# A change to a kernel

A Trainium2 kernel in Tile for eight cores. Each change is traced through the code before it is run; then its result is given, and at the end why.

## The inputs

From the reference program:

~~~python
kernel_name = 'mk_flamingo_gated_d1_seqx_r8_65349a'
~~~

The reference program's inputs, by name, type and shape, before any split over the cores:

~~~text
x: bfloat16 [32, 128, 128]
ctx_1024: bfloat16 [32, 128, 128]
mask_BxS2_ff0: bfloat16 [32, 128]
g_xattn: bfloat16 [1]
g_ffn: bfloat16 [1]
L0_xattn_wq: bfloat16 [128, 128]
L0_xattn_bq: bfloat16 [128]
L0_xattn_wk: bfloat16 [128, 128]
L0_xattn_bk: bfloat16 [128]
L0_xattn_wv: bfloat16 [128, 128]
L0_xattn_bv: bfloat16 [128]
L0_xattn_wo: bfloat16 [128, 128]
L0_xattn_bo: bfloat16 [128]
L0_ffn_gate_w: bfloat16 [128, 8]
L0_ffn_w1: bfloat16 [8, 128, 512]
L0_ffn_w3: bfloat16 [8, 128, 512]
L0_ffn_w2: bfloat16 [8, 512, 128]
~~~

## The kernel

This version passes the check below.

~~~python
from contextlib import ExitStack
import numpy as np
import ml_dtypes
import concourse.bass as bass
from concourse import mybir
from concourse.libnrt import PhysicalAddress, get_dma_mask_from_physical, logical_to_physical_core_id
AX = ("core_a", "core_b", "hbm")
BF = mybir.dt.bfloat16
F32 = mybir.dt.float32
U32 = mybir.dt.uint32
ALU = mybir.AluOpType
ACT = mybir.ActivationFunctionType
NB, S, D, H, DK, E, F = 4, 128, 128, 16, 8, 8, 512
NC = F // 128
def input_shard_spec():
    return {"x": (AX, None, None), "ctx_1024": (AX, None, None), "mask_BxS2_ff0": (AX, None)}
def send_mask(src, dst):
    full = get_dma_mask_from_physical(src, dst)
    engines = [i for i in range(16) if full >> i & 1]
    if len(engines) > 8:
        engines = engines[::2]
    return sum(1 << i for i in engines)
def constants():
    i = np.arange(128)
    window = (np.abs(i[:, None] - i[None, :]) <= 32) | (i[:, None] < 16) | (i[None, :] < 16)
    neg = np.where(window, 0.0, -1e30)
    cb = np.concatenate([np.eye(128), neg, window], 1).astype(ml_dtypes.bfloat16)
    hm = ((i[:, None] // 8) % 4 == np.arange(4)[None, :]).astype(np.float32)
    io = np.tile(np.arange(8, dtype=np.float32), (128, 1))
    hb = (i[:, None] // 8 == np.arange(16)[None, :]).astype(np.float32)
    nf = (i[:, None] > 0).astype(np.float32)
    cf = np.concatenate([np.eye(128, dtype=np.float32), hm, io, hb, nf], 1).astype(np.float32)
    return cb, cf
class Plan:
    TABLE = 1.3
    def __init__(self, slots, hop=0.19):
        self.ops, self.slots, self.hop, self.log, self.done = [], slots, hop, [], set()
    def op(self, key, eng, us, deps, fn, acq=(), rel=(), lead=0.0, tab=None):
        self.ops.append((key, eng, us, tuple(deps), fn, tuple(acq), tuple(rel), lead, tab))
    def run(self, start):
        end, free, table = dict(start), {}, "E"
        pools = {t: [0.0] * n for t, n in self.slots.items()}
        users, need, ready = {}, {}, []
        for i, o in enumerate(self.ops):
            need[i] = sum(d not in end for d in o[3])
            for d in o[3]:
                users.setdefault(d, []).append(i)
            if not need[i]:
                ready.append(i)
        data = {i: max([end[d] + self.hop for d in self.ops[i][3]] + [0.0]) for i in ready}
        while ready:
            best = None
            for i in ready:
                key, eng, us, deps, fn, acq, rel, lead, tab = self.ops[i]
                t0 = max(free.get(eng, 0.0), data[i])
                if eng == "X":
                    t0 = data[i]
                if acq:
                    if len(pools[acq[0]]) < len(acq):
                        continue
                    t0 = max(t0, sorted(pools[acq[0]])[len(acq) - 1] + self.hop)
                rank = t0 - lead + (self.TABLE if tab and tab != table else 0.0)
                if best is None or (rank, i) < best[:2]:
                    best = (rank, i, t0)
            _, i, t0 = best
            ready.remove(i)
            key, eng, us, deps, fn, acq, rel, lead, tab = self.ops[i]
            if tab and tab != table:
                table, us = tab, us + self.TABLE
            for t in acq:
                pools[t].remove(min(pools[t]))
            if eng == "X":
                for e in "AV":
                    free[e] = max(free.get(e, 0.0), t0) + us
                end[key] = max(free["A"], free["V"])
            else:
                end[key] = free[eng] = t0 + us
            for t in rel:
                pools[t].append(end[key])
            for j in users.get(key, ()):
                need[j] -= 1
                if not need[j]:
                    ready.append(j)
                    data[j] = max(end[d] + self.hop for d in self.ops[j][3])
            self.log.append((t0, us, eng, key))
            fn()
            self.done.add(key)
        return end
def kernel(tc, ins, outs):
    nc = tc.nc
    out = outs[0]
    ov = out.rearrange("(r b) t d -> b t r d", b=NB)
    cb_np, cf_np = constants()
    cb_d, cf_d = nc.inline_tensor(cb_np, name="const_bf"), nc.inline_tensor(cf_np, name="const_f32")
    V, A, P, T, SP = nc.vector, nc.scalar, nc.gpsimd, nc.tensor, nc.sync
    with (
        tc.sbuf_pool(name="const", bufs=1) as cst,
        tc.sbuf_pool(name="work", bufs=16) as wk,
        tc.sbuf_pool(name="safe", bufs=1) as sf,
        tc.psum_pool(name="big", bufs=5) as pbig,
        tc.psum_pool(name="misc", bufs=3) as pmisc,
    ):
        def sb(shape, dt, name):
            return cst.tile(shape, dt, name=name)
        X = [sb([128, 2, D], BF, f"X{h}") for h in range(2)]
        C = sb([128, NB, D], BF, "C")
        IDB, MW, CF = sb([128, 128], BF, "IDB"), sb([128, 256], BF, "MW"), sb([128, 157], F32, "CF")
        NEG, WIN = MW[:, 0:128], MW[:, 128:256]
        WQ, WK, WV, WO = (sb([128, 128], BF, n) for n in ("WQ", "WK", "WV", "WO"))
        GW, MK = sb([128, 8], BF, "GW"), sb([128, NB], BF, "MK")
        BQ, BK, BV = (sb([128, 1], BF, n) for n in ("BQ", "BK", "BV"))
        BO, GG = sb([1, 128], BF, "BO"), sb([128, 2], BF, "GG")
        W1, W3 = sb([128, E, F], BF, "W1"), sb([128, E, F], BF, "W3")
        W2 = sb([128, E, NC, D], BF, "W2")
        BIG = sb([128, 1], F32, "BIG")
        HALF, ONES, warm = sb([128, 2], F32, "HALF"), sb([1, 128], BF, "ONES"), sb([128, 2], F32, "warm")
        V.memset(HALF[:], -0.5)
        V.memset(ONES[:], 1.0)
        V.memset(BIG[:], 1e9)
        V.memset(warm[:], 1.0)
        xv = ins["x"].rearrange("b t d -> t b d")
        SP.dma_start(out=X[0][:], in_=xv[:, 0:2])
        A.dma_start(out=C[:], in_=ins["ctx_1024"].rearrange("b t d -> t b d"))
        P.dma_start(out=BK[:], in_=ins["L0_xattn_bk"][:].unsqueeze(1))
        SP.dma_start(out=IDB[:], in_=cb_d[:, 0:128])
        A.dma_start(out=WK[:], in_=ins["L0_xattn_wk"][:])
        SP.dma_start(out=X[1][:], in_=xv[:, 2:4])
        P.dma_start(out=BQ[:], in_=ins["L0_xattn_bq"][:].unsqueeze(1))
        SP.dma_start(out=WQ[:], in_=ins["L0_xattn_wq"][:])
        SP.dma_start(out=MW[:], in_=cb_d[:, 128:384])
        P.dma_start(out=GG[:, 0:1], in_=ins["g_xattn"][:].unsqueeze(0).broadcast_to([128, 1]))
        P.dma_start(out=GG[:, 1:2], in_=ins["g_ffn"][:].unsqueeze(0).broadcast_to([128, 1]))
        P.tensor_tensor(warm[:], warm[:], HALF[:], ALU.pow)
        SP.dma_start(out=CF[:], in_=cf_d[:])
        SP.dma_start(out=WV[:], in_=ins["L0_xattn_wv"][:])
        SP.dma_start(out=MK[:], in_=ins["mask_BxS2_ff0"].rearrange("b s -> s b"))
        SP.dma_start(out=BV[:], in_=ins["L0_xattn_bv"][:].unsqueeze(1))
        SP.dma_start(out=WO[:], in_=ins["L0_xattn_wo"][:])
        SP.dma_start(out=BO[:], in_=ins["L0_xattn_bo"][:].unsqueeze(0))
        SP.dma_start(out=GW[:], in_=ins["L0_ffn_gate_w"][:])
        for lo in range(0, E, 2):
            es = slice(lo, lo + 2)
            SP.dma_start(out=W1[:, es], in_=ins["L0_ffn_w1"][es].rearrange("e d f -> d e f"))
            SP.dma_start(out=W3[:, es], in_=ins["L0_ffn_w3"][es].rearrange("e d f -> d e f"))
            SP.dma_start(out=W2[:, es], in_=ins["L0_ffn_w2"][es].rearrange("e (p c) d -> p e c d", c=NC))
        IDF, HM, IOT, HB, NF = CF[:, 0:128], CF[:, 128:132], CF[:, 132:140], CF[:, 140:156], CF[:, 156:157]
        G = [sb([128, 8, D], BF, f"G{b}") for b in range(NB)]
        A.activation(warm[:], HALF[:], ACT.Exp)
        for b in range(NB):
            V.memset(G[b][:], 0.0)
        CT, XT = sb([128, NB, 128], BF, "CT"), sb([128, NB, 128], BF, "XT")
        KT, QT = sb([128, NB, 128], BF, "KT"), sb([128, NB, 128], BF, "QT")
        QX, VX = sb([128, NB, 4, 128], BF, "QX"), sb([128, NB, H, DK + 1], BF, "VX")
        XN, VR = sb([128, NB, D], BF, "XN"), sb([128, NB, 128], BF, "VR")
        st, mv, rs = sb([128, NB, 6], F32, "st"), sb([128, NB, 2], F32, "mv"), sb([128, NB], F32, "rs")
        TG, EM, TGH = sb([128, 2], F32, "TG"), sb([128, NB], F32, "EM"), sb([128, 1], F32, "TGH")
        X1, BVB = sb([128, NB, D], F32, "XRES"), sb([128, 128], BF, "BVB")
        BR, WOF, GWF = sb([128, 128], F32, "BR"), sb([128, 128], F32, "WOF"), sb([128, 8], F32, "GWF")
        BQF = sb([128, 1], F32, "BQF")
        RD = sb([128, NB, H], F32, "RD")
        ACC, ACC2 = sb([128, NB, D], F32, "ACC"), sb([128, NB, D], F32, "ACC2")
        NT, GWT = sb([128, NB, 128], BF, "NT"), sb([128, NB, E], F32, "GWT")
        PT = [sb([128, 4, 4, 128], BF, f"PT{b}") for b in range(NB)]
        R = sb([128, NB, D], BF, "R")
        OA = [sb([128, H, DK], F32, f"OA{b}") for b in range(NB)]
        kmax, qmax, bound = sb([128, 1], F32, "kmax"), sb([128, 2], F32, "qmax"), sb([128, 1], F32, "bound")
        mok, mba, mbb = (sb([128, NB], F32, n) for n in ("mok", "mba", "mbb"))
        fits, fit = sb([1, 20], F32, "fits"), sb([1, 1], mybir.dt.int32, "fit")
        SCALE, SAFE = float(1.0 / np.sqrt(DK)), 75.0
        t = {}
        plan = Plan({"b": 5, "m": 3})
        op = plan.op
        def rstd(dst, var):
            P.tensor_scalar(dst, var, 1e-5, None, ALU.add)
            P.tensor_tensor(dst, dst, HALF[:, 0:dst.shape[1]], ALU.pow)
        def psum(key, pool, tag, shape, dt=F32):
            t[key] = pool.tile(shape, dt, name=key.rstrip("0123456789_"), tag=tag)
            return t[key]
        def bn(h):
            for b in (2 * h, 2 * h + 1):
                V.bn_stats(st[:, b], X[h][:, b - 2 * h])
            for b in (2 * h, 2 * h + 1):
                V.bn_aggr(mv[:, b], st[:, b])
        def xn(h):
            for b in (2 * h, 2 * h + 1):
                V.tensor_scalar(XN[:, b], X[h][:, b - 2 * h], mv[:, b, 0:1], rs[:, b:b + 1], ALU.subtract, ALU.mult)
        def xt(h):
            p = psum(f"xt{h}", pmisc, "m", [128, 2, 128], BF)
            for b in (2 * h, 2 * h + 1):
                T.transpose(p[:, b - 2 * h], XN[:, b], IDB[:])
        def qx(h):
            hb = slice(2 * h, 2 * h + 2)
            for v in range(4):
                V.tensor_scalar(QX[:, hb, v], QT[:, hb], HM[:, v:v + 1], None, ALU.mult)
        def qbias(h, hb):
            if h == 0:
                A.activation(QT[:, hb], t["q0"][:], ACT.Identity, bias=BQ[:])
            else:
                V.tensor_scalar(QT[:, hb], t["q1"][:], BQF[:], None, ALU.add)
        def ct():
            p = psum("ct", pmisc, "m", [128, NB, 128], BF)
            for b in range(NB):
                T.transpose(p[:, b], C[:, b], IDB[:])
        def vmm():
            p = psum("v", pbig, "b", [128, NB, 128])
            for b in range(NB):
                T.matmul(p[:, b], CT[:, b], WV[:], start=True, stop=True)
        def vx():
            V.tensor_tensor(VX[:, :, :, 0:DK], t["v"][:].rearrange("p b (h k) -> p b h k", h=H),
                            EM[:].unsqueeze(2).unsqueeze(3).broadcast_to([128, NB, H, DK]), ALU.mult)
        def brow():
            p = psum("br", pmisc, "m", [128, 128])
            T.matmul(p[:], BVB[:], WO[:], start=True, stop=False)
            T.matmul(p[:], ONES[:], BO[:], start=False, stop=True)
        op("BQF", "P", 0.12, ["bq"], lambda: P.tensor_copy(BQF[:], BQ[:]))
        op("bn0", "V", 0.62, ["x0"], lambda: bn(0), lead=0.5)
        op("rs0", "P", 0.95, ["bn0"], lambda: rstd(rs[:, 0:2], mv[:, 0:2, 1]))
        op("ct", "T", 0.43, ["c"], ct, ["m"], lead=0.3)
        op("CT", "V", 0.35, ["ct"], lambda: V.tensor_copy(CT[:], t["ct"][:]), (), ["m"], lead=0.2)
        op("k", "T", 0.45, ["CT", "wk"], lambda: T.matmul(psum("k", pbig, "b", [128, NB, 128])[:], WK[:], CT[:], start=True, stop=True), ["b"], lead=0.3)
        op("KT", "A", 0.57, ["k", "bk"], lambda: A.activation(KT[:], t["k"][:], ACT.Identity, bias=BK[:]), (), ["b"], lead=0.3)
        op("bn1", "V", 0.62, ["x1"], lambda: bn(1))
        op("xn0", "V", 0.45, ["rs0"], lambda: xn(0), lead=0.4)
        op("rs1", "P", 0.95, ["bn1"], lambda: rstd(rs[:, 2:4], mv[:, 2:4, 1]))
        for h in range(2):
            hb = slice(2 * h, 2 * h + 2)
            if h == 1:
                op("xn1", "V", 0.45, ["rs1"], lambda: xn(1), lead=0.3)
            op(f"xt{h}", "T", 0.25, [f"xn{h}"], lambda h=h: xt(h), ["m"], lead=0.4)
            op(f"XT{h}", "V", 0.2, [f"xt{h}"], lambda h=h, hb=hb: V.tensor_copy(XT[:, hb], t[f"xt{h}"][:]), (), ["m"], lead=0.4)
            op(f"q{h}", "T", 0.25, [f"XT{h}", "wq"], lambda h=h, hb=hb: T.matmul(psum(f"q{h}", pbig, "b", [128, 2, 128])[:], WQ[:], XT[:, hb], start=True, stop=True), ["b"], lead=0.4)
            op(f"QT{h}", "AV"[h], 0.36, [f"q{h}", "BQF" if h else "bq"], lambda h=h, hb=hb: qbias(h, hb), (), ["b"], lead=0.3)
            op(f"qx{h}", "V", 0.8, [f"QT{h}", "cf"], lambda h=h: qx(h), lead=0.4)
        X_ = mybir.AxisListType.X
        def mask_bad():
            P.tensor_scalar(mba[:], MK[:], -20.0, None, ALU.is_ge)
            P.tensor_scalar(mbb[:], MK[:], 9.0, None, ALU.is_le)
            P.tensor_tensor(mba[:], mba[:], mbb[:], ALU.mult)
            P.tensor_scalar(mbb[:], MK[:], -1000.0, NF, ALU.is_le, ALU.mult)
            P.tensor_tensor(mba[:], mba[:], mbb[:], ALU.add)
            P.tensor_scalar(mok[:], mba[:], -1.0, 1.0, ALU.mult, ALU.add)
        def bounds():
            p = psum("row", pmisc, "m", [1, 20])
            T.matmul(p[:, 0:16], bound[:], HB, start=True, stop=True)
            T.matmul(p[:, 16:20], BIG[:], mok[:], start=True, stop=True)
        op("mbad", "P", 1.2, ["mk", "cf"], mask_bad)
        op("kmax", "V", 0.6, ["KT"], lambda: V.reduce_max(kmax[:], KT[:].rearrange("p b t -> p (b t)"), X_, apply_absolute_value=True))
        for h in range(2):
            op(f"qmax{h}", "V", 0.34, [f"QT{h}"], lambda h=h: V.reduce_max(
                qmax[:, h:h + 1], QT[:, 2 * h:2 * h + 2].rearrange("p b t -> p (b t)"), X_, apply_absolute_value=True))
        op("bound", "V", 0.2, ["kmax", "qmax0", "qmax1"], lambda: V.scalar_tensor_tensor(
            bound[:], qmax[:, 0:1], qmax[:, 1:2], kmax[:], ALU.max, ALU.mult), lead=0.4)
        op("row", "T", 0.2, ["bound", "mbad"], bounds, ["m"], lead=0.4)
        op("fits", "V", 0.08, ["row"], lambda: V.tensor_scalar(fits[:], t["row"][:], SAFE / SCALE, None, ALU.is_le), (), ["m"], lead=0.4)
        op("fit", "V", 0.08, ["fits"], lambda: V.tensor_reduce(fit[:], fits[:], X_, ALU.min), lead=0.4)
        def safe_attention():
            def stile(name, shape, dt=F32):
                return sf.tile(shape, dt, name=name)
            kd, qd, vd = (tc.dram_tile([NB, 128, 128], BF, name=n) for n in ("safe_k", "safe_q", "safe_v"))
            A.dma_start(out=kd.rearrange("b c s -> c b s"), in_=KT[:])
            A.dma_start(out=qd.rearrange("b c s -> c b s"), in_=QT[:])
            A.dma_start(out=vd.rearrange("b s c -> s b c"), in_=VR[:])
            for b in range(NB):
                mk, qn = stile("s_mk", [128, 128], BF), stile("s_qn", [128, 128], BF)
                A.dma_start(out=mk[:], in_=ins["mask_BxS2_ff0"][b:b + 1].broadcast_to([128, 128]))
                A.dma_start(out=qn[:], in_=qd[b].rearrange("c s -> s c"))
                qs, add = stile("s_q", [128, H, DK]), stile("s_add", [128, 128])
                V.tensor_scalar(qs[:].rearrange("p h k -> p (h k)"), qn[:], SCALE, None, ALU.mult)
                V.scalar_tensor_tensor(add[:], NEG, 3.3e8, mk[:], ALU.mult, ALU.add)
                for u in range(2):
                    hs, cs = slice(8 * u, 8 * u + 8), slice(64 * u, 64 * u + 64)
                    kb = stile("s_kv", [128, 64, 128], BF)
                    A.dma_start(out=kb[:], in_=kd[b, cs].unsqueeze(0).broadcast_to([128, 64, 128]))
                    pr, s, o = stile("s_pr", [128, 8192]), stile("s_s", [128, 8, 128]), stile("s_o", [128, 8, DK])
                    mx, dn = stile("s_mx", [128, 8]), stile("s_dn", [128, 8])
                    ps = pr[:].rearrange("p (h s k) -> p h s k", h=8, s=128)
                    pv = pr[:].rearrange("p (h k s) -> p h k s", h=8, s=128)
                    V.tensor_tensor(ps, kb[:].rearrange("p (h k) s -> p h s k", h=8),
                                    qs[:, hs].unsqueeze(2).broadcast_to([128, 8, 128, DK]), ALU.mult)
                    V.tensor_reduce(s[:], ps, X_, ALU.add)
                    V.tensor_tensor(s[:], s[:], add[:].unsqueeze(1).broadcast_to([128, 8, 128]), ALU.add)
                    V.reduce_max(mx[:], s[:], X_)
                    V.tensor_tensor(s[:], s[:], mx[:].unsqueeze(2).broadcast_to([128, 8, 128]), ALU.subtract)
                    A.activation(s[:], s[:], ACT.Exp)
                    V.tensor_reduce(dn[:], s[:], X_, ALU.add)
                    V.reciprocal(dn[:], dn[:])
                    vb = stile("s_kv", [128, 128, 64], BF)
                    A.dma_start(out=vb[:], in_=vd[b, :, cs].unsqueeze(0).broadcast_to([128, 128, 64]))
                    V.tensor_tensor(pv, vb[:].rearrange("p s (h k) -> p h k s", h=8),
                                    s[:].unsqueeze(2).broadcast_to([128, 8, DK, 128]), ALU.mult)
                    V.tensor_reduce(o[:], pv, X_, ALU.add)
                    dst = OA[b][:, hs] if f"O{b}" in plan.done else VX[:, b, hs, 0:DK]
                    V.tensor_tensor(dst, o[:], dn[:].unsqueeze(2).broadcast_to([128, 8, DK]), ALU.mult)
        def guard():
            ok = nc.values_load(fit[0:1, 0:1], engines=(mybir.EngineType.Activation, mybir.EngineType.DVE, mybir.EngineType.SP))
            with tc.If(ok == 0, preferred_fallthrough_block=False):
                safe_attention()
                V.tensor_scalar(NEG, IDF, 1e30, -1e30, ALU.mult, ALU.add)
                V.memset(QX[:], 0.0)
                V.memset(VX[:, :, :, DK], 1.0)
                for b in range(NB):
                    for g in range(4):
                        if f"O{b}" in plan.done:
                            continue
                        if f"exp{b}{g}" in plan.done:
                            V.tensor_copy(PT[b][:, g], IDB[:].unsqueeze(1).broadcast_to([128, 4, 128]))
                        elif f"mask{b}{g}" in plan.done:
                            V.tensor_copy(t[f"s{b}_{g}"][:], NEG.unsqueeze(1).broadcast_to([128, 4, 128]))
        op("guard", "X", 0.4, ["fit", "O0", "VR", "VX", "VX1", "qx1"], guard)
        def smask(b, g):
            T.matmul(psum(f"s{b}_{g}", pbig, "b", [128, 4, 128])[:], IDB[:], NEG.unsqueeze(1).broadcast_to([128, 4, 128]), start=True, stop=False)
        def scores(b, gs):
            for g in gs:
                rows = slice(32 * g, 32 * g + 32)
                T.matmul(t[f"s{b}_{g}"][:], KT[rows, b], QX[rows, b], start=False, stop=True)
        def attn_ops(b):
            for h in range(2):
                gs = (2 * h, 2 * h + 1)
                for g in gs:
                    op(f"mask{b}{g}", "T", 0.43 if b == 0 else 0.25, ["neg"], lambda g=g: smask(b, g), ["b"])
                op(f"s{'ab'[h]}{b}", "T", 0.5 if b == 0 else 0.35, [f"mask{b}{g}" for g in gs] + [f"qx{b // 2}", "KT"],
                   lambda gs=gs: scores(b, gs), lead=0.5)
            for g in range(4):
                op(f"exp{b}{g}", "A", 0.48, [f"s{'aabb'[g]}{b}"], lambda g=g: A.activation(PT[b][:, g], t[f"s{b}_{g}"][:], ACT.Exp, scale=SCALE), (), ["b"], 0.2, "E")
        def attend_ops(b):
            w = {}
            def pv():
                fp = psum(f"fp{b}", pmisc, "m", [128, 512])
                w["o"] = fp[:, 0:144].rearrange("p (h k) -> p h k", h=H)
                w["ot"], w["w"], w["n"], w["l"] = fp[:, 144:272], fp[:, 272:400], fp[:, 0:128], fp[:, 400:408]
                for h in range(H):
                    T.matmul(w["o"][:, h], PT[b][:, h // 4, h % 4], VX[:, b, h], start=True, stop=True)
            def tile(n, shape, dt=F32):
                w[n] = wk.tile(shape, dt, name=n)
                return w[n][:]
            k = f"exp{b}3"
            def seq(name, eng, us, fn, extra=(), acq=(), rel=()):
                nonlocal k
                op(f"{name}{b}", eng, us, [k, *extra], fn, acq, rel, lead=0.3 - 0.03 * b)
                k = f"{name}{b}"
            seq("pv", "T", 0.42, pv, (["guard"] if b else []) + ["VX", "VX1", f"exp{b}0", f"exp{b}1", f"exp{b}2"], ["m"])
            seq("rd", "V", 0.17, lambda: V.reciprocal(RD[:, b], w["o"][:, :, DK]))
            seq("O", "V", 0.2, lambda: V.tensor_tensor(OA[b][:], w["o"][:, :, 0:DK], RD[:, b].unsqueeze(2).broadcast_to([128, H, DK]), ALU.mult))
            seq("ot", "T", 0.13, lambda: T.transpose(w["ot"], OA[b][:].rearrange("p h k -> p (h k)"), IDF), ["guard"])
            seq("OT", "V", 0.2, lambda: V.tensor_copy(tile("OT", [128, 128]), w["ot"]))
            seq("wo", "T", 0.26, lambda: T.matmul(w["w"], w["OT"][:], WOF[:], start=True, stop=True), ["WOF"])
            seq("x2", "V", 0.27, lambda: V.scalar_tensor_tensor(ACC[:, b], w["w"], TG[:, 0:1], X1[:, b], ALU.mult, ALU.add), ["X1"])
            seq("st", "V", 0.2, lambda: V.bn_stats(tile("st2", [128, 6]), ACC[:, b]))
            seq("mv", "V", 0.08, lambda: V.bn_aggr(tile("mv2", [128, 2]), w["st2"][:]))
            seq("r2", "P", 0.8, lambda: rstd(tile("rs2", [128, 1]), w["mv2"][:, 1:2]))
            seq("N2", "V", 0.26, lambda: V.tensor_scalar(tile("N2", [128, 128]), ACC[:, b], w["mv2"][:, 0:1], w["rs2"][:], ALU.subtract, ALU.mult))
            seq("n", "T", 0.13, lambda: T.transpose(w["n"], w["N2"][:], IDF))
            seq("NT", "V", 0.2, lambda: V.tensor_copy(NT[:, b], w["n"]))
            seq("NTF", "A", 0.17, lambda: A.copy(tile("NTF", [128, 128]), w["n"]))
            seq("l", "T", 0.15, lambda: T.matmul(w["l"], w["NTF"][:], GWF[:], start=True, stop=True), ["WOF"])
            seq("lg", "V", 0.08, lambda: V.tensor_copy(tile("lg", [128, 8]), w["l"]), (), (), ["m"])
            seq("top", "V", 0.08, lambda: V.max(tile("top", [128, 8]), w["lg"][:]))
            op(f"dl{b}", "P", 0.15, [k], lambda: P.tensor_tensor(tile("dl", [128, 1]), w["top"][:, 0:1], w["top"][:, 1:2], ALU.subtract))
            seq("idx", "V", 0.08, lambda: V.max_index(tile("idx", [128, 8], U32), w["top"][:], w["lg"][:]))
            seq("idf", "P", 0.13, lambda: P.tensor_copy(tile("idf", [128, 2]), w["idx"][:, 0:2]))
            op(f"th{b}", "A", 0.1, [f"dl{b}"], lambda: A.activation(tile("th", [128, 1]), w["dl"][:], ACT.Tanh, scale=0.5))
            def weights():
                ww = tile("ww", [128, 2])
                P.tensor_scalar(ww[:, 0:1], w["th"][:], 1.0, TGH[:], ALU.add, ALU.mult)
                P.tensor_tensor(ww[:, 1:2], TG[:, 1:2], ww[:, 0:1], ALU.subtract)
                P.tensor_scalar(tile("g0", [128, 8]), IOT, w["idf"][:, 0:1], ww[:, 0:1], ALU.is_equal, ALU.mult)
                P.tensor_scalar(tile("g1", [128, 8]), IOT, w["idf"][:, 1:2], ww[:, 1:2], ALU.is_equal, ALU.mult)
                P.tensor_tensor(GWT[:, b], w["g0"][:], w["g1"][:], ALU.add)
            seq("gw", "P", 1.35, weights, [f"th{b}", "TGH"])
        attn_ops(0)
        op("EM", "A", 0.1, ["mk"], lambda: A.activation(EM[:], MK[:], ACT.Exp), tab="E")
        op("TG", "A", 0.1, ["gg"], lambda: A.activation(TG[:], GG[:], ACT.Tanh))
        op("v", "T", 0.3, ["CT", "wv"], vmm, ["b"])
        op("VR", "A", 0.57, ["v"], lambda: A.copy(VR[:], t["v"][:]))
        op("VX", "V", 0.61, ["VR", "EM"], vx, (), ["b"])
        op("VX1", "P", 0.3, ["EM"], lambda: P.tensor_copy(VX[:, :, :, DK], EM[:].unsqueeze(2).broadcast_to([128, NB, H])))
        attn_ops(1)
        op("BVB", "P", 0.23, ["wo"], lambda: P.tensor_copy(BVB[:], BV[:].broadcast_to([128, 128])))
        op("WOF", "P", 0.4, ["wo", "gw"], lambda: (P.tensor_copy(WOF[:], WO[:]), P.tensor_copy(GWF[:], GW[:])))
        op("TGH", "P", 0.2, ["TG"], lambda: P.tensor_scalar(TGH[:], TG[:, 1:2], 0.5, None, ALU.mult))
        op("br", "T", 0.25, ["BVB"], brow, ["m"])
        op("BR", "V", 0.26, ["br", "TG"], lambda: V.tensor_scalar(BR[:], t["br"][:], TG[:, 0:1], None, ALU.mult), (), ["m"])
        op("X1", "P", 1.3, ["BR"], lambda: [P.tensor_tensor(X1[:, 2 * h:2 * h + 2], X[h][:], BR[:].unsqueeze(1).broadcast_to([128, 2, 128]), ALU.add) for h in range(2)])
        attend_ops(0)
        attn_ops(2)
        attend_ops(1)
        attn_ops(3)
        attend_ops(2)
        attend_ops(3)
        def expert_ops(b, e):
            w = {}
            w1v = W1[:, e].rearrange("d (p c) -> d c p", c=NC)
            w3v = W3[:, e].rearrange("d (p c) -> d c p", c=NC)
            def hmm(name, wv):
                w[name] = pbig.tile([128, NC, 128], F32, name=name, tag="b")
                for c in range(NC):
                    T.matmul(w[name][:, c], wv[:, c], NT[:, b], start=True, stop=True)
            def silu():
                w["sl"] = wk.tile([128, NC, 128], BF, name="sl")
                A.activation(w["sl"][:], w["h1"][:], ACT.Silu)
            def hh():
                w["hh"] = wk.tile([128, NC, 128], BF, name="hh")
                V.tensor_tensor(w["hh"][:], w["h3"][:], w["sl"][:], ALU.mult)
            def ymm():
                w["y"] = pmisc.tile([128, 128], F32, name="y", tag="m")
                for c in range(NC):
                    T.matmul(w["y"][:], w["hh"][:, c], W2[:, e, c], start=(c == 0), stop=(c == NC - 1))
            n = f"{b}{e}"
            op(f"h1{n}", "T", 0.27, [f"NT{b}", f"w1{e // 2}"], lambda: hmm("h1", w1v), ["b"], lead=0.0)
            op(f"h3{n}", "T", 0.27, [f"h1{n}", f"w3{e // 2}"], lambda: hmm("h3", w3v), ["b"], lead=0.0)
            op(f"sl{n}", "A", 0.48, [f"h1{n}"], silu, (), ["b"], 0.0, "S")
            op(f"hh{n}", "V", 0.6, [f"h3{n}", f"sl{n}"], hh, (), ["b"])
            op(f"y{n}", "T", 0.27, [f"hh{n}", f"w2{e // 2}"], ymm, ["m"])
            gw = GWT[:, b, e:e + 1]
            if e in (0, 2):
                op(f"z{n}", "V", 0.26, [f"y{n}", f"gw{b}"], lambda: V.scalar_tensor_tensor(ACC[:, b], w["y"][:], gw, ACC[:, b], ALU.mult, ALU.add), (), ["m"])
            elif e == 7:
                op(f"z{n}", "V", 0.26, [f"y{n}", f"S{b}"], lambda: V.scalar_tensor_tensor(R[:, b], w["y"][:], gw, ACC[:, b], ALU.mult, ALU.add), (), ["m"])
            else:
                def scaled():
                    w["ya"] = wk.tile([128, 128], F32, name="ya") if e > 1 else None
                    A.activation(w["ya"][:] if e > 1 else ACC2[:, b], w["y"][:], ACT.Copy, scale=gw)
                op(f"z{n}", "A", 0.25, [f"y{n}", f"gw{b}"], scaled, (), ["m"])
                if e > 1:
                    op(f"a{n}", "P", 0.41, [f"z{n}", f"z{b}1"], lambda: P.tensor_tensor(ACC2[:, b], ACC2[:, b], w["ya"][:], ALU.add))
            if e == 6:
                op(f"S{b}", "P", 0.41, [f"a{b}3", f"a{b}4", f"a{b}5", f"a{n}", f"z{b}0", f"z{b}2"], lambda: P.tensor_tensor(ACC[:, b], ACC[:, b], ACC2[:, b], ALU.add))
        with ExitStack() as stack:
            cc = None
            def open_collective():
                nonlocal cc
                cc = stack.enter_context(tc.collective(replica_groups=[list(range(8))], shared_outs=[g[:] for g in G], sems=NB))
            def send(b):
                for arm in tc.SwitchCoreId([mybir.EngineType.Pool]):
                    rank = arm.logical % 8
                    if rank == 0:
                        cc.wait_entry_barrier(synchronizes=[G[b][:]])
                        cc.wait_inc(cc.sems[b], 7 * 8, acquire=[G[b][:]])
                    else:
                        root = logical_to_physical_core_id(arm.logical - rank, arm.node_id_4, trn_type="TRN2")
                        pa = PhysicalAddress.from_phys(root, node_id=arm.node_id_4)
                        cc.remote_dma(G[b][:, rank, :], R[:, b], remote_sem=cc.sems[b], pid=pa.pnc,
                                      routing_id=pa.rid, dma_engine_mask=send_mask(arm.pa.phys, root))
                SP.dma_start(out=ov[b][:, 0], in_=R[:, b])
                SP.dma_start(out=ov[b][:, 1:8], in_=G[b][:, 1:8])
            for b in range(NB):
                for e in range(E):
                    expert_ops(b, e)
                op(f"send{b}", "P", 1.0, [f"z{b}7", "coll"], lambda b=b: send(b))
            op("coll", "P", 0.6, ["X1"], open_collective)
            eng = mybir.EngineType
            stack.enter_context(tc.manual_schedule(engines={eng.PE, eng.Activation, eng.DVE, eng.Pool}))
            arrive = {"x0": 2.43, "c": 3.37, "x1": 3.9, "wk": 3.6, "bk": 3.6, "wq": 4.2, "neg": 4.5, "bq": 4.3, "cf": 4.9,
                      "wv": 5.2, "mk": 5.7, "wo": 6.4, "gg": 5.7, "gw": 7.1}
            for i in range(12):
                arrive[("w1", "w3", "w2")[i % 3] + str(i // 3)] = 8.0 + 0.78 * i
            plan.run(arrive)
~~~

## The check

Each version is built for the chip and then run in the instruction-level simulator with its race detector on. The run must end, and the outputs must be finite and agree with the reference within bounds. A version can fail by a data race, a semaphore race, a deadlock, NaN or inf, wrong values, a read of memory that it has not written, or a refusal by the build. The simulator fills memory that was never written with NaN and refuses most reads of bytes that still belong to an earlier tile. Tile gives a tile its slot at its first write; tiles of one tag take their slots in the order in which the code first writes them, while other ready work may be reordered; a deadlock over slots is found when the kernel is built.

## Change 1, to the kernel above

~~~diff
--- before.py
+++ after.py
@@ -144,10 +144,12 @@
             SP.dma_start(out=W3[:, es], in_=ins["L0_ffn_w3"][es].rearrange("e d f -> d e f"))
             SP.dma_start(out=W2[:, es], in_=ins["L0_ffn_w2"][es].rearrange("e (p c) d -> p e c d", c=NC))
         IDF, HM, IOT, HB, NF = CF[:, 0:128], CF[:, 128:132], CF[:, 132:140], CF[:, 140:156], CF[:, 156:157]
-        G = [sb([128, 8, D], BF, f"G{b}") for b in range(NB)]
+        G = [tc.dram_tile([7, 128, D], BF, name=f"G{b}") for b in range(NB)]
         A.activation(warm[:], HALF[:], ACT.Exp)
-        for b in range(NB):
-            V.memset(G[b][:], 0.0)
+        Z = sb([128, 7 * D], BF, "Z")
+        V.memset(Z[:], 0.0)
+        for g in G:
+            SP.dma_start(out=g.rearrange("r t d -> (r t d)").rearrange("(p f) -> p f", p=128), in_=Z[:])
         CT, XT = sb([128, NB, 128], BF, "CT"), sb([128, NB, 128], BF, "XT")
         KT, QT = sb([128, NB, 128], BF, "KT"), sb([128, NB, 128], BF, "QT")
         QX, VX = sb([128, NB, 4, 128], BF, "QX"), sb([128, NB, H, DK + 1], BF, "VX")
@@ -429,29 +431,29 @@
             cc = None
             def open_collective():
                 nonlocal cc
-                cc = stack.enter_context(tc.collective(replica_groups=[list(range(8))], shared_outs=[g[:] for g in G], sems=NB))
+                cc = stack.enter_context(tc.collective(replica_groups=[list(range(8))], shared_outs=G, sems=NB))
             def send(b):
                 for arm in tc.SwitchCoreId([mybir.EngineType.Pool]):
                     rank = arm.logical % 8
                     if rank == 0:
-                        cc.wait_entry_barrier(synchronizes=[G[b][:]])
-                        cc.wait_inc(cc.sems[b], 7 * 8, acquire=[G[b][:]])
+                        cc.wait_entry_barrier(synchronizes=[G[b]])
+                        cc.wait_inc(cc.sems[b], 7 * 8, acquire=[G[b]])
                     else:
                         root = logical_to_physical_core_id(arm.logical - rank, arm.node_id_4, trn_type="TRN2")
                         pa = PhysicalAddress.from_phys(root, node_id=arm.node_id_4)
-                        cc.remote_dma(G[b][:, rank, :], R[:, b], remote_sem=cc.sems[b], pid=pa.pnc,
+                        cc.remote_dma(G[b][rank - 1], R[:, b], remote_sem=cc.sems[b], pid=pa.pnc,
                                       routing_id=pa.rid, dma_engine_mask=send_mask(arm.pa.phys, root))
                 SP.dma_start(out=ov[b][:, 0], in_=R[:, b])
-                SP.dma_start(out=ov[b][:, 1:8], in_=G[b][:, 1:8])
+                SP.dma_start(out=out.rearrange("(r b) t d -> b r t d", b=NB)[b, 1:8], in_=G[b])
             for b in range(NB):
                 for e in range(E):
                     expert_ops(b, e)
                 op(f"send{b}", "P", 1.0, [f"z{b}7", "coll"], lambda b=b: send(b))
-            op("coll", "P", 0.6, ["X1"], open_collective)
+            op("coll", "P", 0.6, ["X1", "zero"], open_collective)
             eng = mybir.EngineType
             stack.enter_context(tc.manual_schedule(engines={eng.PE, eng.Activation, eng.DVE, eng.Pool}))
             arrive = {"x0": 2.43, "c": 3.37, "x1": 3.9, "wk": 3.6, "bk": 3.6, "wq": 4.2, "neg": 4.5, "bq": 4.3, "cf": 4.9,
-                      "wv": 5.2, "mk": 5.7, "wo": 6.4, "gg": 5.7, "gw": 7.1}
+                      "wv": 5.2, "mk": 5.7, "wo": 6.4, "gg": 5.7, "gw": 7.1, "zero": 22.0}
             for i in range(12):
                 arrive[("w1", "w3", "w2")[i % 3] + str(i // 3)] = 8.0 + 0.78 * i
             plan.run(arrive)
~~~

### Trace

Step 1. The diff, in order.
- Hunk 1a: `G` changes from four SBUF tiles [128, 8, 128] BF to four DRAM tiles [7, 128, 128] BF.
- Hunk 1b: four `V.memset(G[b][:], 0.0)` go. An SBUF tile `Z` [128, 896] BF is added, with one memset and four SP DMAs from `Z` into the `G` tiles.
- Hunk 2a: `shared_outs=G` replaces the list of `g[:]`.
- Hunk 2b: `synchronizes` and `acquire` name `G[b]`.
- Hunk 2c: the remote destination becomes `G[b][rank - 1]` instead of `G[b][:, rank, :]`.
- Hunk 2d: the last output DMA becomes DRAM to DRAM, `G[b]` into `out` rows 1 to 7.
- Hunk 2e: "coll" gains the dependency "zero", which gets an arrival time of 22.0.

Step 2. Shapes of the zeroing. `g.rearrange("r t d -> (r t d)")` has 7·128·128 = 114688 elements. Splitting with p=128 leaves f = 896, and `Z` has 7·128 = 896 columns. Both sides are [128, 896] BF, with no cast, so an SP-issued DMA is legal. The four DMAs cover all of each tile. `V.memset(Z[:], 0.0)` is the only writer of `Z` and comes first in the code, so the DMAs have a read-after-write dependency that Tile turns into a wait.

Step 3. Space. The old `G` took 4·8·128·2 = 8192 bytes per partition. `Z` takes 1792, so SBUF use falls by 6400 bytes per partition. Each DRAM tile holds 229376 bytes, which is small against HBM.

Step 4. Can `G[b]` be used without `[:]`? The passing code treats `dram_tile` results as access patterns: `kd.rearrange("b c s -> c b s")` goes straight into a DMA, and `qd[b].rearrange(...)` is indexed and rearranged. Those lines do not show a bare DRAM tile as an operand, so the type is inferred rather than proved. The new zeroing line uses the same rearrange form; `in_=G[b]` and `shared_outs=G` rest on the inference.

Step 5. Indices by rank. The old slot of rank r was column r of 8, with column 0 unused. The new slot is r − 1 of 7: rank 1 gives 0, rank 4 gives 3, rank 7 gives 6. Each is [128, 128], equal to the source `R[:, b]`, whose 128 partitions are dim 0. No two ranks share a slot.

Step 6. Output mapping. `out.rearrange("(r b) t d -> b r t d", b=NB)[b, 1:8]` is [7, 128, 128], like `G[b]`. Index i in `G[b]` holds rank i + 1 and lands in r = i + 1. For b = 0 and rank 1 that is row 4 of `out`; for b = 3 and rank 7 it is row 31. The old `ov[b][:, 1:8]` mapped the same ranks to the same rows with the token dimension first. The other DMA, `ov[b][:, 0]`, touches r = 0 only, so the two writes are disjoint. The slowest dimension is 7, so by the Trainium skill's rule for choosing engines the copy spreads over at most 7 of them; the remaining increments are posted by the sequencer and full completion is still 16. That costs speed only.

Step 7. Does the semaphore count still reach its target? The wait is `7 * 8` = 56 on `cc.sems[b]`. Seven ranks send once each per b, and `send_mask`, which is unchanged, cuts a larger set to 8 by `engines[::2]`. The destination block is [128, 128], like the source. Each b has its own semaphore, so a fast send for b = 1 cannot satisfy the wait for b = 0.

Step 8. Can the zeroing on the root land over received data? Previously a Vector memset preceded the collective; now an SP DMA does, and its issue does not mean completion. The Trainium skill says only the full semaphore increment shows that the DMA data have landed. The zeroing writes are recorded on the same `G` tiles that `tc.collective(..., shared_outs=G, ...)` names, so opening the collective must wait for their full completion as for any earlier writer. The 22.0 is only a modelled time, not a synchronization; if the real DMA is later, Pool stalls at the opening. How the ready signal is formed inside the collective is not printed, but the lines give it the right buffers.

Step 9. Does the root read before arrival? On rank 0, Pool executes `cc.wait_inc(cc.sems[b], 7 * 8, acquire=[G[b]])` before SP reads `G[b]`. The acquire names the whole tile, so the SP copy depends on it. On other ranks the local `G[b]` holds the zeros from step 2, so no NaN is read there, and their outputs keep the zeros of the old memset.

Step 10. Could the later "coll" close a cycle? "coll" needs "X1" and "zero"; "zero" is in `arrive`, hence in `end` from the start. Every `send{b}` depends on "coll". Nothing else waits for "coll", so Pool's order in the plan remains topological. The physical zero DMAs need only the memset of `Z`, an early Vector instruction, and SP work queued ahead, which are input loads. No path leads from them back to Pool's later work.

Step 11. Is a DRAM destination legal for the remote write? The skill speaks of a remote DMA into HBM as something that occurs, so the transfer kind exists. Addressing differs from SBUF: `pid=pa.pnc` and `routing_id=pa.rid` select the root core, while the DRAM tile's address on the root must be resolved by the builder. The lines that do so are left out. `shared_outs` names the tiles for the collective, which is the printed place where they are declared shared. No printed line shows a refusal, but this remains the largest exposure.

Step 12. Weighing. Shapes, slots, counts and local ordering agree, and zeroed bytes precede every read. The riskiest new access is `cc.remote_dma(G[b][rank - 1], ...)` into the root's DRAM after an asynchronous zeroing; `shared_outs=G` and the `acquire=[G[b]]` wait close its ordering. A build refusal over DRAM sharing is the main alternative. The forecast is that the version passes.

Verdict before the run: it passes the check (chance of passing: 70 in 100).

### Result

The version passed the check.

## Why change 1 passed

A near version produced NaN or inf:

~~~text
concourse.bass_interp.WorkerFailure: Worker process crashed during simulation: 2 (exit code 1), 5 (exit code 1)
Worker 2 raised bass_rust.NonfiniteError: G0_170 has 114688 nan elements, 100%
(The other workers' errors are in this exception's `raised`, and on stderr.)
~~~

From that version to this one:

~~~diff
--- before.py
+++ after.py
@@ -147,4 +147,8 @@
         G = [tc.dram_tile([7, 128, D], BF, name=f"G{b}") for b in range(NB)]
         A.activation(warm[:], HALF[:], ACT.Exp)
+        Z = sb([128, 7 * D], BF, "Z")
+        V.memset(Z[:], 0.0)
+        for g in G:
+            SP.dma_start(out=g.rearrange("r t d -> (r t d)").rearrange("(p f) -> p f", p=128), in_=Z[:])
         CT, XT = sb([128, NB, 128], BF, "CT"), sb([128, NB, 128], BF, "XT")
         KT, QT = sb([128, NB, 128], BF, "KT"), sb([128, NB, 128], BF, "QT")
@@ -446,9 +450,9 @@
                     expert_ops(b, e)
                 op(f"send{b}", "P", 1.0, [f"z{b}7", "coll"], lambda b=b: send(b))
-            op("coll", "P", 0.6, ["X1"], open_collective)
+            op("coll", "P", 0.6, ["X1", "zero"], open_collective)
             eng = mybir.EngineType
             stack.enter_context(tc.manual_schedule(engines={eng.PE, eng.Activation, eng.DVE, eng.Pool}))
             arrive = {"x0": 2.43, "c": 3.37, "x1": 3.9, "wk": 3.6, "bk": 3.6, "wq": 4.2, "neg": 4.5, "bq": 4.3, "cf": 4.9,
-                      "wv": 5.2, "mk": 5.7, "wo": 6.4, "gg": 5.7, "gw": 7.1}
+                      "wv": 5.2, "mk": 5.7, "wo": 6.4, "gg": 5.7, "gw": 7.1, "zero": 22.0}
             for i in range(12):
                 arrive[("w1", "w3", "w2")[i % 3] + str(i // 3)] = 8.0 + 0.78 * i
~~~

The easiest place to break is a core that is not the root. `send` runs `SP.dma_start(out=out.rearrange(...)[b, 1:8], in_=G[b])` after the switch, so every core copies its own `G[b]` to `out`. Only the root's `G[b]` receives data, through `cc.remote_dma(G[b][rank - 1], ...)`. On the other seven cores nothing sends into it.

What keeps it right is the loop `SP.dma_start(out=g.rearrange(...), in_=Z[:])` after `V.memset(Z[:], 0.0)`. It fills all 7·128·128 = 114688 elements of each tile with zeros on every core. In the passing kernel `V.memset(G[b][:], 0.0)` did this for the SBUF tiles.

The near version lacks those lines; the other differing lines only give "coll" a modelled time, "zero", and write no memory. Its message says that `G0_170` has 114688 NaN elements, 100%, in worker 2; worker 5 also crashed, but its error is not printed. The count is exactly one whole `G0` tile. The message names no reading instruction; in the printed code only the copy into `out` reads `G[b]`. The rule, that the simulator fills unwritten memory with NaN, comes from the check's text.

On the root, `cc.wait_inc(cc.sems[b], 7 * 8, acquire=[G[b]])` makes the later SP read wait for 56. The run reported no race between the zeroing and the peers' writes. No chip run was made.

The trace in hindsight. Step 9 decided it: on other ranks "the local `G[b]` holds the zeros from step 2, so no NaN is read there".

Step 9 is false in "Pool executes `cc.wait_inc(cc.sems[b], 7 * 8, acquire=[G[b]])`": by default the call executes nothing and holds no engine; it declares 56, and this core's later accesses to `G[b]` wait for it.

Step 8's ordering at the opening and step 11's address of the DRAM tile on the root rested on left-out lines, and step 4's bare tile operand on inference. Step 7's 8 increments per send assumed an unprinted engine mask. The pass settles these for the build and the simulator only. Step 12 ranked the remote write above the non-root read that the near version's run points to.

To carry over. When a buffer that only one core receives into moves to new memory, and every core copies it to an output, check that each core that receives nothing writes all of it locally before that copy.
